# A change to a kernel

A Trainium2 kernel in raw Bass. Each change is traced through the code before it is run; then its result is given, and at the end why.

## The inputs

From the reference program:

~~~python
kernel_name = 'mk_gnn_preln_d1_gnn_r64_6adb9f'
_drawn_inputs = setup_inputs
def setup_inputs(seed: int=0):
    np.random.seed(seed)
    _w = jnp.asarray
    def _rec_inputs():
        import jax
        import jax.numpy as jnp
        _gk = jax.random.key(seed)
        x = -0.000202 + 1 * jax.random.normal(jax.random.fold_in(_gk, 1), (50000, 128), jnp.float32)
        src = jax.random.randint(jax.random.fold_in(_gk, 2), (12500,), 0, 50000, jnp.int32)
        dst = jax.random.randint(jax.random.fold_in(_gk, 3), (12500,), 0, 50000, jnp.int32)
        _o = jnp.argsort(dst, stable=True)
        src = src[_o]
        dst = dst[_o]
        return (x, src, dst)
    x, src, dst = _rec_inputs()
    def _L0_gnn_setup():
        import jax, jax.numpy as jnp
        import numpy as np
        N, E, D_IN, H, D_OUT = (50000, 25000, 128, 512, 128)
        def _gin_agg(x, edge_index):
            src, dst = (edge_index[0], edge_index[1])
            return x + jax.ops.segment_sum(x[src], dst, num_segments=N)
        key = jax.random.key(seed)
        ks = jax.random.split(key, 10)
        feature = jax.random.normal(ks[0], (N, D_IN), dtype=jnp.float32)
        edge_index = jax.random.randint(ks[1], (2, E), 0, N, dtype=jnp.int64)
        def lin(k, fan_in, fan_out):
            kw, kb = jax.random.split(k)
            bound = 1.0 / np.sqrt(fan_in)
            w = jax.random.uniform(kw, (fan_in, fan_out), jnp.float32, -bound, bound)
            b = jax.random.uniform(kb, (fan_out,), jnp.float32, -bound, bound)
            return (w, b)
        w1, b1 = lin(ks[2], D_IN, H)
        w2, b2 = lin(ks[3], H, H)
        w3, b3 = lin(ks[4], H, H)
        w4, b4 = lin(ks[5], H, D_OUT)
        return {'feature': feature, 'edge_index': edge_index, 'w1': w1, 'b1': b1, 'w2': w2, 'b2': b2, 'w3': w3, 'b3': b3, 'w4': w4, 'b4': b4}
    _L0_gnn_all = _L0_gnn_setup()
    _L0_gnn_in = {k: v for k, v in _L0_gnn_all.items() if k in ('w1', 'b1', 'w2', 'b2', 'w3', 'b3', 'w4', 'b4')}
    del _L0_gnn_all
    return {'x': x, 'src': src, 'dst': dst, 'L0_gnn_w1': _L0_gnn_in['w1'], 'L0_gnn_b1': _L0_gnn_in['b1'], 'L0_gnn_w2': _L0_gnn_in['w2'], 'L0_gnn_b2': _L0_gnn_in['b2'], 'L0_gnn_w3': _L0_gnn_in['w3'], 'L0_gnn_b3': _L0_gnn_in['b3'], 'L0_gnn_w4': _L0_gnn_in['w4'], 'L0_gnn_b4': _L0_gnn_in['b4']}
def setup_inputs(seed=0):
    import zlib
    import numpy as np
    out = dict(_drawn_inputs(seed))
    spreads = {}
    factors = {'L0_gnn_b1': 8.0, 'L0_gnn_b2': 7.789, 'L0_gnn_b3': 5.893}
    for name, (base, spread) in spreads.items():
        noise = np.random.default_rng([zlib.crc32(name.encode()), seed]).standard_normal(out[name].shape)
        drawn = base * np.exp(spread * noise) if base else spread * noise
        out[name] = jnp.asarray(drawn.astype(out[name].dtype))
    for name, factor in factors.items():
        out[name] = (out[name] * factor).astype(out[name].dtype)
    return out
~~~

## The kernel

This version passes the check below. Parts that the changes do not touch are left out, as marked.

~~~python
from contextlib import ExitStack
import concourse.bass as bass
from concourse import mybir
P = 128
ROWS = 512
SUB = ROWS // P
EPS = 1e-5
F32 = mybir.dt.float32
F32R = mybir.dt.float32r
I32 = mybir.dt.int32
ALU = mybir.AluOpType
ACT = mybir.ActivationFunctionType
def wait(engine, sem, value):
    if isinstance(value, int) and value <= 0:
        return
    engine.wait_ge(sem, value)
def gnn_kernel(nc, x, src, dst, w1, b1, w2, b2, w3, b3, w4, b4, out):
    N, D = x.shape
    E = src.shape[0]
    H = w1.shape[1]
    KC = H // P
    T = -(-N // ROWS)
    TE = -(-E // P)
    TE2 = TE + TE % 2
    TE4 = (TE + 2 + 3) // 4 * 4
    LAST_E = E - (TE - 1) * P
    TRASH = N
# ... lines 28 to 35 stand in the diff
    agg_table = nc.dram_tensor("agg_table", [SUM_ROWS, D], F32).ap()
    key_rows = nc.dram_tensor("key_rows", [TE4 * P], F32).ap()
    win_rows = nc.dram_tensor("win_rows", [TE4 * P], F32).ap()
    ctx = ExitStack()
    with ctx:
        def sb(name, shape, dt=F32):
            return ctx.enter_context(nc.sbuf_tensor(name, shape, dt))
        def sem(name):
            return ctx.enter_context(nc.semaphore(name))
        w_hi = {n: sb(f"w{n}_hi", [P, s], F32R) for n, s in ((1, H), (2, KC * H), (3, KC * H), (4, KC * D))}
        w_lo = {n: sb(f"w{n}_lo", [P, s], F32R) for n, s in ((1, H), (2, KC * H), (3, KC * H), (4, KC * D))}
        NB = 3 * KC + 1
        b_nat = sb("b_nat", [NB, P])
        b_cols = sb("b_cols", [P, NB])
        b1_col, b2_col, b3_col = (b_cols[:, k * KC:(k + 1) * KC] for k in range(3))
        b4_col = b_cols[:, 3 * KC:NB]
        b3_row = sb("b3_row", [P, H])
# ... lines 53 to 58 stand in the diff
        agg_in = sb("agg_in", [P, 2, SUB * D])
        h0 = sb("h0", [P, 2, SUB * D])
        hT_hi = sb("hT_hi", [P, 2, ROWS], F32R)
        hT_lo = sb("hT_lo", [P, 2, ROWS], F32R)
# ... lines 63 to 77 left out
        key_all = sb("key_all", [P, TE4])
        win_all = sb("win_all", [P, TE4])
        edge_no = sb("edge_no", [P, TE4])
        src_f = sb("src_f", [P, TE4])
        src_all = sb("src_all", [P, TE4], I32)
        dst_all = sb("dst_all", [P, TE4], I32)
        from_all = sb("from_all", [P, TE4], I32)
        rep_all = sb("rep_all", [P, TE4], I32)
        nat = sb("nat", [P, 6, P])
        nat_i = sb("nat_i", [P, 2, P], I32)
        bad = sb("bad", [P, 4])
# ... lines 89 to 94 stand in the diff
        from_f = sb("from_f", [P, TE4])
        trash = sb("trash", [P, 1])
        e_key = sb("e_key", [P, 2])
        e_cnt = sb("e_cnt", [P, 3])
        e_from = [sb(f"e_from{q}", [P, 1], I32) for q in range(4)]
        e_dst = [sb(f"e_dst{q}", [P, 1], I32) for q in range(4)]
        e_rep = [sb(f"e_rep{q}", [P, 1], I32) for q in range(4)]
        e_row = sb("e_row", [P, 4, P])
        e_eq = sb("e_eq", [P, 2, 3, P], F32R)
        e_junk = sb("e_junk", [P, P])
# ... lines 105 to 121 left out
        f_res = [h0[:, 0, q * D:(q + 1) * D] for q in range(2)]
        f_out = [x_res[:, 0, q * D:(q + 1) * D] for q in range(2)]
        c_tot = agg_in[:, 0, :]
        w_raw = {1: x_res[:, 0, :], 2: z_out[:, 0, :], 3: z_out[:, 1, :], 4: x_res[:, 1, :]}
# ... lines 126 to 141 stand in the diff
        e_summed, e_sum_ready = sem("e_summed"), sem("e_sum_ready")
        scattered = [sem(f"scattered{q}") for q in range(2)]
        x_loaded = [sem(f"x_loaded{q}") for q in range(2)]
# ... lines 145 to 157 left out
        waited = sem("waited")
# ... lines 159 to 172 left out
        def apart(engine):
            engine.sem_inc(waited, 1)
        def node_rows(table, n):
            base = N - ROWS if isinstance(n, int) and n == T - 1 else n * ROWS
            return table[bass.ds(base, ROWS), :].rearrange("(p j) f -> p (j f)", j=SUB)
        def filled(n, q):
            return 8 * (n - q) + 16
        def node_loop(engine, body):
            for i in range(FIRST, LOOP0):
                body(i, i % 2)
            with engine.Fori(LOOP0, LOOP1, 2) as i:
                body(i, LOOP0 % 2)
                body(i + 1, 1 - LOOP0 % 2)
            for i in range(LOOP1, T + 3):
# ... lines 187 to 204 stand in the diff
            if o_exists(o) and (not isinstance(o, int) or o >= E0):
                with engine.If(general_case < 1):
# ... lines 207 to 212 stand in the diff
            return not isinstance(e, int) or 0 <= e < TE4
        def filled4(n, r):
            return 4 * (n - r) + 16
        def quad_loop(engine, body):
# ... lines 217 to 224 left out
        def is_general(engine):
            engine.wait_ge(setup_done, 1)
            return engine.value_load(general_i[0:1, 0:1], min_val=0, max_val=1)
# ... lines 228 to 232 left out
        def tail_sync(sp):
            general_case = is_general(sp)
            with sp.If(general_case > 0):
                sp.dma_start(z_sums.rearrange("(p r) f -> p r f", p=P),
                             zeros[:, None, 0:H].broadcast_to([P, SUM_ROWS // P, H])).then_inc(c_zeroed, 16)
                def key_load(o):
                    sp.wait_ge(c_idx, o + 1)
                    sp.dma_start(e_row[:, 0, :], key_rows[None, bass.ds(o * P, P)].broadcast_to([P, P]))\
# ... lines 241 to 246 stand in the diff
                    wait(sp, t_eq, s - 3)
                    sp.dma_start(e_row[:, r, :], win_rows[None, bass.ds(s * P, P)].broadcast_to([P, P]))\
                      .then_inc(t_row[r], 16)
            quad_loop(sp, step)
        def tail_pool(pool):
            for n in (T - 2, T - 1):
                pool.wait_ge(out_stored[n % 2], filled(n, n % 2))
                pool.wait_ge(z_stored[n % 2], filled(n, n % 2))
            def step(s, r, summed):
# ... lines 256 to 283 left out
            general_case = is_general(pool)
            with pool.If(general_case > 0):
                def add(o):
# ... lines 287 to 303 left out
        def tail_act(act):
            general_case = is_general(act)
            with act.If(general_case > 0):
                def add(o):
# ... lines 308 to 312 left out
            def step(s, r):
                if t_exists(s):
                    act.wait_ge(t_g[r], filled4(s, r))
                    wait(act, t_sum_ps, s - 2)
                    act.activation(g_hi[r], g_in[r], ACT.Copy).then_inc(t_hi, 1)
                e, q = s - 2, r % 2
                if t_exists(e):
                    act.wait_ge(t_tr_ps, e + 1)
                    wait(act, t_o_ps, e - 1)
                    act.activation(f_hi[q], X[q][:, :], ACT.Relu).then_inc(t_a_hi, 1)
            quad_loop(act, step)
        def tail_dve(dve):
            general_case = is_general(dve)
            with dve.If(general_case > 0):
                def add(o):
# ... lines 328 to 383 left out
        def tail_pe(pe, product):
            general_case = is_general(pe)
            with pe.If(general_case > 0):
                def add(o):
# ... lines 388 to 392 left out
            def step(s, r):
                q = r % 2
                e = s - 2
                if t_exists(e):
                    pe.wait_ge(t_pre, e + 1)
                    wait(pe, t_a_lo, e - 1)
                    for c in range(KC):
                        last = pe.transpose(X[q][:, c * P:(c + 1) * P], f_pre[q][:, c * P:(c + 1) * P], ident[:, :])
                    last.then_inc(t_tr_ps, 1)
                e = s - 3
                if t_exists(e):
                    pe.wait_ge(t_a_lo, e + 1)
                    wait(pe, t_res, e - 1)
                    product(X[3 - q][:, 0:D], lambda a, k: (f_hi, f_lo)[a][1 - q][:, k * P:(k + 1) * P],
                            lambda b, k: (w_hi, w_lo)[b][4][:, k * D:(k + 1) * D], KC).then_inc(t_o_ps, 1)
                e = s - 1
                if t_exists(e):
                    pe.wait_ge(t_lo, s + 1 if t_exists(s) else TE4)
                    pe.wait_ge(t_eq, e + 1)
                    wait(pe, t_sum, e - 1)
                    blocks = [d for d in (-1, 0, 1) if t_exists(e + d)]
                    for d in blocks:
                        for m, part in enumerate((g_hi, g_lo)):
                            last = pe.matmul(Y[1 - q][:, :], e_eq[:, 1 - q, d + 1, :], part[(r + 3 + d) % 4],
                                             start=(d == blocks[0] and m == 0), stop=(d == blocks[-1] and m == 1))
                    last.then_inc(t_sum_ps, 1)
            quad_loop(pe, step)
        @block.sync
        def _(sp):
            sp.wait_ge(pool_const, 2)
            for k, table in enumerate((dst, src)):
                sp.dma_start(nat_i[0:TE - 1, k, :], table[0:(TE - 1) * P].rearrange("(t c) -> t c", c=P))\
# ... lines 425 to 451 stand in the diff
            def load_agg(n, q):
                wait(sp, hT_ps, n - 1)
                o = min(n + LAG, TE2 - 1) if isinstance(n, int) else n + LAG
                odd = o % 2 if isinstance(n, int) else q
                sp.wait_ge(scattered[odd], filled(o, odd))
                sp.dma_start(agg_in[:, q, :], node_rows(agg_table, n)).then_inc(agg_loaded[q], 16)
            def store_z(n, q):
                sp.wait_ge(z_copied, SUB * (n + 1))
                if isinstance(n, int) and n == T - 1:
                    sp.wait_ge(z_stored[1 - q], filled(T - 2, 1 - q))
                sp.dma_start(node_rows(z_table, n), z_out[:, q, :]).then_inc(z_stored[q], 16)
            def load_res(n, q):
                wait(sp, out_stored[q], filled(n, q) - 16)
                sp.dma_start(x_res[:, q, :], node_rows(x, n)).then_inc(res_loaded[q], 16)
            def store_out(n, q):
                sp.wait_ge(out_ready, n + 1)
                if isinstance(n, int) and n == T - 1:
                    sp.wait_ge(out_stored[1 - q], filled(T - 2, 1 - q))
                sp.dma_start(node_rows(out, n), x_res[:, q, :]).then_inc(out_stored[q], 16)
# ... lines 471 to 480 stand in the diff
                if exists(i + 3):
                    load_agg(i + 3, 1 - q)
                if exists(i - 3):
                    store_out(i - 3, 1 - q)
# ... lines 485 to 487 left out
        def _(pool):
            pool.iota(nat_i[0:TE4, 0, :], pattern=[[1, P]], base=N - (TE - 1) * P, channel_multiplier=P)\
                .then_inc(pool_const, 1)
            pool.memset(nat_i[0:TE4, 1, :], 0).then_inc(pool_const, 1)
# ... lines 492 to 512 stand in the diff
                wait(pool, e_nmr, o - 1)
# ... lines 514 to 530 stand in the diff
                pool.tensor_tensor(rstd[:, q, :], mv[:, q, :, 1], half_neg[:, 0:SUB], ALU.pow).then_inc(root_ready, 1)
            def node_add(n, q):
                pool.wait_ge(h0_ready, n + 1)
                pool.wait_ge(agg_loaded[q], filled(n, q))
                pool.tensor_tensor(agg_in[:, q, :], agg_in[:, q, :], h0[:, q, :], ALU.add).then_inc(h1_ready, 1)
            def low_h2(n, c, q):
# ... lines 537 to 543 stand in the diff
                if exists(i):
# ... lines 545 to 570 stand in the diff
                act.activation(e_h[:, q, :], e_x[:, q, :], ACT.Relu, bias=e_rstd[:, q, 1:2], scale=e_rstd[:, q, 0:1])\
                   .then_inc(e_h_ready, 1)
                act.wait_ge(e_h_ready, o + 1)
                wait(act, e_summed, o - 1)
                act.activation(e_h_hi[:, q, :], e_h[:, q, :], ACT.Copy).then_inc(e_hi_ready, 1)
            def edge_sum(o, q):
                act.wait_ge(e_summed, o + 1)
                wait(act, scattered[q], filled(o, q) - 16)
                act.activation(e_sum[:, q, :], HB[:, 0:D], ACT.Copy).then_inc(e_sum_ready, 1)
# ... lines 580 to 586 stand in the diff
                for j in (2 * half, 2 * half + 1):
                    last = act.activation(h0[:, q, j * D:(j + 1) * D], x_in[:, q, j * D:(j + 1) * D], ACT.Relu,
# ... lines 589 to 591 left out
            def upper_hT(n, q):
                act.wait_ge(hT_ps, n + 1)
                wait(act, l1_ps, KC * (n - 1))
                act.activation(hT_hi[:, q, :], HB[:, :], ACT.Copy).then_inc(hT_hi_ready, 1)
# ... lines 596 to 598 left out
            def upper_1(n, c, q):
                act.wait_ge(r1_ready, KC * n + c + 1)
                wait(act, l2_ps, KC * (n - 1))
                act.activation(a1_hi[:, q, c, :], L1B[:, :], ACT.Copy).then_inc(a1_hi_ready, 1)
# ... lines 603 to 624 left out
            def step(i, q):
# ... lines 626 to 656 left out
        def _(dve):
            chain = [0]
            def link(instruction):
# ... lines 660 to 728 stand in the diff
                dve.wait_ge(e_stat, 2 * o + 1)
                wait(dve, e_root, o - 1)
                apart(dve)
                dve.bn_aggr(e_mv[:, q, 0:2], e_bn[:, :]).then_inc(e_stat, 1)
                dve.wait_ge(e_stat, 2 * o + 2)
                dve.tensor_scalar(e_mv[:, q, 2:3], e_mv[:, q, 1:2], EPS, None, ALU.add).then_inc(e_var, 1)
            def edge_bias(o, q):
                dve.wait_ge(e_root, o + 1)
                wait(dve, e_h_ready, o - 1)
                dve.scalar_tensor_tensor(e_rstd[:, q, 1:2], e_mv[:, q, 0:1], -1.0, e_rstd[:, q, 0:1],
                                         ALU.mult, ALU.mult).then_inc(e_nmr, 1)
            def edge_low(o, q):
                dve.wait_ge(e_hi_ready, o + 1)
                wait(dve, e_summed, o - 1)
                dve.tensor_tensor(e_h_lo[:, q, :], e_h[:, q, :], e_h_hi[:, q, :].bitcast(F32), ALU.subtract)\
                   .then_inc(e_lo_ready, 1)
            def edge_norm(o, q):
# ... lines 746 to 752 stand in the diff
                    last = dve.bn_stats(bn[:, j, :], x_in[:, q, j * D:(j + 1) * D])
                last.then_inc(n_stat, 1)
# ... lines 755 to 762 left out
                dve.tensor_scalar(mv[:, q, :, 1], mv[:, q, :, 1], EPS, None, ALU.add).then_inc(var_ready, 1)
# ... lines 764 to 787 left out
            def copy_z(n, j, q):
                dve.wait_ge(z_ps, SUB * n + j + 1)
                wait(dve, zT_ps, KC * (n - 1))
                wait(dve, z_stored[q], filled(n, q) - 16)
# ... lines 792 to 796 left out
            def add_res(n, q):
                dve.wait_ge(o_ps, n + 1)
# ... lines 799 to 806 stand in the diff
                        low_1(i + 1, c, 1 - q)
                    if c == 0 and exists(i + 3):
# ... lines 809 to 834 left out
        def _(pe):
            PARTS = ((0, 0), (0, 1), (1, 0))
            def product(ps, left, right, ks):
                for k in range(ks):
                    for m, (a, b) in enumerate(PARTS):
                        last = pe.matmul(ps, left(a, k), right(b, k), start=(k == 0 and m == 0),
                                         stop=(k == ks - 1 and m == 2))
# ... lines 842 to 862 stand in the diff
                edge = min(n + E0, TE2 - 1) if isinstance(n, int) else n + E0
                pe.wait_ge(e_sum_ready, edge + 1)
                for j in range(SUB):
# ... lines 866 to 916 left out
            def step(i, q):
                if isinstance(i, int) and i == FIRST:
                    pe.wait_ge(w_low, 4)
                for c in range(KC):
                    if exists(i + 1):
                        layer1(i + 1, c, 1 - q)
                    if exists(i):
                        layer2(i, c, q)
                    if exists(i - 2):
                        transpose_z(i - 2, c, q)
                    if exists(i - 1):
                        layer3(i - 1, c, 1 - q)
                    if c == 0 and exists(i - 3):
                        layer4(i - 3, 3)
                    if c > 0 and exists(i - 2):
                        layer4(i - 2, c - 1)
                    if c == 1 and exists(i + 2):
                        transpose_in(i + 2, q)
                    if c == 2 and exists(i - 3):
                        transpose_out(i - 3, i + 3 if exists(i + 2) else T)
                    if c == 3:
                        newest = min(i, T + 2) - 3 if isinstance(i, int) else i - 3
                        edge_part(pe, general_case, edge_product(newest), i + E0 + 3, 1 - q)
# ... lines 940 to 957 left out
~~~

## The check

Each version is built for the chip and then run in the instruction-level simulator with its race detector on. The run must end, and the outputs must be finite and agree with the reference within bounds. A version can fail by a data race, a semaphore race, a deadlock, NaN or inf, wrong values, a read of memory that it has not written, or a refusal by the build. The simulator fills memory that was never written with NaN and refuses most reads of bytes that still belong to an earlier tile.

## Change 1, to the kernel above

~~~diff
--- before.py
+++ after.py
@@ -28,8 +28,13 @@
     SUM_ROWS = -(-(N + P) // P) * P
     E0, LAG = 4, 2
     FIRST, LOOP0 = -4, 4
-    LOOP1 = LOOP0 + (TE2 - (E0 + 4) - LOOP0) // 2 * 2
+    LEAD = 4
+    ZERO_FIRST = 2 * LEAD
+    ZERO_LATE = SUM_ROWS // ROWS - 2
+    AHEAD = ZERO_FIRST - FIRST
+    LOOP1 = LOOP0 + (ZERO_LATE - AHEAD - LOOP0) // 2 * 2
     assert D == P and H % P == 0 and SUB == KC == 4 and TE4 <= P and T >= 16 and TE4 >= 20
+    assert SUM_ROWS % ROWS == 0 and E0 <= LEAD and AHEAD >= E0 + 3 + LEAD and LOOP1 <= TE2 - (E0 + 4)
     assert LOOP0 + 2 <= LOOP1 <= T - 3 and TE2 + LAG <= T + E0 + 3 and (TE2 - E0) % 2 == 0
     z_table = nc.dram_tensor("z_table", [N, H], F32).ap()
     z_sums = nc.dram_tensor("z_sums", [SUM_ROWS, H], F32).ap()
@@ -53,6 +58,7 @@
         b4_row = sb("b4_row", [P, D])
         ident = sb("ident", [P, P])
         upper = sb("upper", [P, P])
+        shift_up = sb("shift_up", [P, P])
         ones = sb("ones", [P, P])
         zeros = sb("zeros", [P, ROWS])
         x_in = sb("x_in", [P, 2, SUB * D])
@@ -89,6 +95,8 @@
         general = sb("general", [P, 1])
         general_i = sb("general_i", [P, 1], I32)
         iota_nat = sb("iota_nat", [P, P], I32)
+        lane_nat = sb("lane_nat", [P, P], I32)
+        lane_col = sb("lane_col", [P, 1], I32)
         iota_col = sb("iota_col", [P, TE4], I32)
         half_neg = sb("half_neg", [P, SUB])
         dst_f = sb("dst_f", [P, TE4])
@@ -126,16 +134,22 @@
         banks = [ctx.enter_context(nc.psum_tensor(f"bank{i}", [P, 512], F32)) for i in range(8)]
         X, Y, HB, OB = banks[0:4], banks[4:6], banks[6], banks[7]
         L1B, ZTB, Z = banks[0], banks[1], banks[2:4]
-        edges_loaded, consts_loaded, w_loaded = sem("edges_loaded"), sem("consts_loaded"), sem("w_loaded")
+        edges_loaded, consts_loaded = sem("edges_loaded"), sem("consts_loaded")
+        w_loaded = {n: sem(f"w{n}_loaded") for n in range(1, 5)}
         biases_loaded, bias_tr, b_cols_ready = sem("biases_loaded"), sem("bias_tr"), sem("b_cols_ready")
         pool_const = sem("pool_const")
         w_split, w_low = sem("w_split"), sem("w_low")
         setup = sem("setup")
         edge_tr, rows_stored, shifted = sem("edge_tr"), sem("rows_stored"), sem("shifted")
+        rep_nat_ready, rep_tr, rep_ready = sem("rep_nat_ready"), sem("rep_tr"), sem("rep_ready")
+        p_row, p_link, p_done = sem("p_row"), sem("p_link"), sem("p_done")
         bad_ready, bad_sum = sem("bad_ready"), sem("bad_sum")
-        window_ready, setup_done, agg_zeroed = sem("window_ready"), sem("setup_done"), sem("agg_zeroed")
+        window_ready, setup_done = sem("window_ready"), sem("setup_done")
+        agg_zeroed, all_zeroed = sem("agg_zeroed"), sem("all_zeroed")
+        block_zeroed = [sem(f"block_zeroed{q}") for q in range(2)]
+        src_ready = sem("src_ready")
         row_loaded = [sem(f"row_loaded{q}") for q in range(2)]
-        e_idx, e_link, e_compared = sem("e_idx"), sem("e_link"), sem("e_compared")
+        e_compared = sem("e_compared")
         gathered = [sem(f"gathered{q}") for q in range(2)]
         e_stat, e_var, e_root, e_nmr = sem("e_stat"), sem("e_var"), sem("e_root"), sem("e_nmr")
         e_h_ready, e_hi_ready, e_lo_ready = sem("e_h_ready"), sem("e_hi_ready"), sem("e_lo_ready")
@@ -187,18 +201,20 @@
                 body(i, i % 2)
         def exists(n):
             return not isinstance(n, int) or 0 <= n < T
-        def edges_ahead(engine, first, rest):
-            for o in range(E0 + 1):
-                if o < E0:
-                    first(o, o % 2)
-                if o > 0:
-                    rest(o - 1, (o - 1) % 2)
+        def filled_zero(b):
+            return 8 * (b - ZERO_FIRST - b % 2) + 16
+        def edges_all(engine, first, rest, unrolled=False):
             general_case = is_general(engine)
             with engine.If(general_case > 0):
-                with engine.Fori(E0, TE2, 2) as o:
-                    for q in range(2):
-                        first(o + q, q)
-                        rest(o + q, q)
+                if unrolled:
+                    for o in range(E0, TE2):
+                        first(o, o % 2)
+                        rest(o, o % 2)
+                else:
+                    with engine.Fori(E0, TE2, 2) as o:
+                        for q in range(2):
+                            first(o + q, q)
+                            rest(o + q, q)
                 engine.wait_ge(e_sum_ready, TE2)
             return general_case
         def edge_part(engine, general_case, part, o, q):
@@ -207,6 +223,10 @@
                     part(o, q)
         def nothing(o, q):
             pass
+        def each_edge_tile(engine, body):
+            body(0)
+            with engine.Fori(1, TE2) as o:
+                body(o)
         def o_exists(o):
             return not isinstance(o, int) or 0 <= o < TE2
         def t_exists(e):
@@ -241,6 +261,8 @@
                       .then_inc(c_row, 16)
                 each_tile(sp, key_load)
                 sp.wait_ge(c_done, CHAIN_END)
+            sp.wait_ge(window_ready, 1)
+            sp.dma_start(win_rows.rearrange("(t c) -> t c", c=P), nat[0:TE4, 4, :]).then_inc(rows_stored, 16)
             sp.wait_ge(rows_stored, 32)
             def step(s, r):
                 if t_exists(s):
@@ -425,27 +447,39 @@
                   .then_inc(edges_loaded, 16)
                 sp.dma_start(nat_i[TE - 1:TE, k, 0:LAST_E], table[(TE - 1) * P:E].rearrange("(t c) -> t c", t=1))\
                   .then_inc(edges_loaded, 16)
-            sp.dma_start(w_raw[1], w1).then_inc(w_loaded, 16)
-            for n, table in ((2, w2), (3, w3), (4, w4)):
-                sp.dma_start(w_raw[n].rearrange("p (k n) -> p k n", k=KC), table.rearrange("(k p) n -> p k n", p=P))\
-                  .then_inc(w_loaded, 16)
-            sp.wait_ge(pool_const, 3)
-            sp.dma_start(agg_table.rearrange("(p r) f -> p r f", p=P),
-                         zeros[:, None, 0:D].broadcast_to([P, SUM_ROWS // P, D])).then_inc(agg_zeroed, 16)
-            sp.wait_ge(setup, 2)
+            sp.wait_ge(setup, 3)
             sp.dma_start(key_rows.rearrange("(t c) -> t c", c=P), nat[0:TE4, 0, :]).then_inc(rows_stored, 16)
+            for n in range(2):
+                sp.dma_start(x_in[:, n, :], node_rows(x, n)).then_inc(x_loaded[n], 16)
             sp.wait_ge(rows_stored, 16)
-            span = (TE4 - 2) * P
-            sp.dma_start(nat[0:TE4 - 2, 2, :], key_rows[1:1 + span].rearrange("(t c) -> t c", c=P)).then_inc(shifted, 16)
-            sp.dma_start(nat[0:TE4 - 2, 3, :], key_rows[P + 1:P + 1 + span].rearrange("(t c) -> t c", c=P))\
-              .then_inc(shifted, 16)
+            def row_load(o, slot):
+                return sp.dma_start(e_row[:, slot, :], key_rows[None, bass.ds(o * P, P)].broadcast_to([P, P]))
             def edge_load(o, q):
                 wait(sp, e_compared, o - 1)
-                sp.dma_start(e_row[:, q, :], key_rows[None, bass.ds(o * P, P)].broadcast_to([P, P]))\
-                  .then_inc(row_loaded[q], 16)
-            general_case = edges_ahead(sp, edge_load, nothing)
-            sp.wait_ge(window_ready, 1)
-            sp.dma_start(win_rows.rearrange("(t c) -> t c", c=P), nat[0:TE4, 4, :]).then_inc(rows_stored, 16)
+                row_load(o, q).then_inc(row_loaded[q], 16)
+            edge_load(0, 0)
+            edge_load(1, 1)
+            unsorted = is_general(sp)
+            with sp.If(unsorted > 0):
+                sp.wait_ge(pool_const, 3)
+                rows = (ZERO_LATE - ZERO_FIRST) * ROWS
+                sp.dma_start(agg_table[ZERO_FIRST * ROWS:ZERO_LATE * ROWS, :].rearrange("(p r) f -> p r f", p=P),
+                             zeros[:, None, 0:D].broadcast_to([P, rows // P, D])).then_inc(all_zeroed, 16)
+                def rep_load(o):
+                    wait(sp, p_done, o)
+                    row_load(o, 2).then_inc(p_row, 16)
+                each_edge_tile(sp, rep_load)
+            for o in range(2, E0):
+                edge_load(o, o % 2)
+            general_case = edges_all(sp, edge_load, nothing)
+            def zero_block(b, q):
+                wait(sp, block_zeroed[q], 8 * (b - ZERO_FIRST - q))
+                sp.dma_start(node_rows(agg_table, b), zeros[:, :]).then_inc(block_zeroed[q], 16)
+            def zero_and_load(o, q):
+                b = o - (E0 + 4) + AHEAD
+                if not isinstance(b, int) or b < ZERO_LATE:
+                    zero_block(b, q)
+                edge_load(o, q)
             def load_x(n, q):
                 wait(sp, h0_ready, n - 1)
                 sp.dma_start(x_in[:, q, :], node_rows(x, n)).then_inc(x_loaded[q], 16)
@@ -471,10 +505,10 @@
             def step(i, q):
                 if isinstance(i, int) and i == FIRST:
                     sp.wait_ge(w_low, 4)
-                edge_part(sp, general_case, edge_load, i + E0 + 4, q)
+                edge_part(sp, general_case, zero_and_load, i + E0 + 4, q)
                 if exists(i - 2):
                     store_z(i - 2, q)
-                if exists(i + 4):
+                if exists(i + 4) and not (isinstance(i, int) and i + 4 < 2):
                     load_x(i + 4, q)
                 if exists(i - 2):
                     load_res(i - 2, q)
@@ -492,21 +526,23 @@
             pool.memset(zeros[:, :], 0.0).then_inc(pool_const, 1)
             pool.memset(ones[:, :], 1.0).then_inc(pool_const, 1)
             pool.memset(ident[:, :], 0.0).then_inc(pool_const, 1)
-            pool.wait_ge(pool_const, 5)
+            pool.memset(shift_up[:, :], 0.0).then_inc(pool_const, 1)
+            pool.wait_ge(pool_const, 6)
             pool.affine_select(out=ident[:, :], in_=ident[:, :], compare_op=ALU.not_equal, fill=1.0, base=0,
+                               pattern=[[-1, P]], channel_multiplier=1).then_inc(pool_const, 1)
+            pool.affine_select(out=shift_up[:, :], in_=shift_up[:, :], compare_op=ALU.not_equal, fill=1.0, base=-1,
                                pattern=[[-1, P]], channel_multiplier=1).then_inc(pool_const, 1)
             pool.affine_select(out=upper[:, :], in_=ones[:, :], compare_op=ALU.is_gt, fill=0.0, base=0,
                                pattern=[[1, P]], channel_multiplier=-1).then_inc(pool_const, 1)
-            pool.iota(rep_all[:, :], pattern=[[0, TE4]], base=TRASH, channel_multiplier=1).then_inc(pool_const, 1)
+            pool.iota(lane_col[:, :], pattern=[[0, 1]], base=TRASH, channel_multiplier=1).then_inc(pool_const, 1)
+            pool.iota(lane_nat[0:TE4, :], pattern=[[1, P]], base=TRASH, channel_multiplier=0).then_inc(pool_const, 1)
             pool.iota(iota_nat[0:TE4, :], pattern=[[1, P]], base=0, channel_multiplier=P).then_inc(pool_const, 1)
             pool.iota(iota_col[:, :], pattern=[[P, TE4]], base=0, channel_multiplier=1).then_inc(pool_const, 1)
             pool.memset(half_neg[:, :], -0.5).then_inc(pool_const, 1)
             def gather(o, q):
-                pool.wait_ge(e_idx, o + 1)
                 wait(pool, e_h_ready, o - 1)
-                apart(pool)
                 pool.indirect_dma_start(e_x[:, q, :], None, x,
-                                        bass.IndirectOffsetOnAxis(ap=e_from[q][:, 0:1], axis=0))\
+                                        bass.IndirectOffsetOnAxis(ap=src_all[:, o:o + 1], axis=0))\
                     .then_inc(gathered[q], 16)
             def inverse_root(o, q):
                 pool.wait_ge(e_var, o + 1)
@@ -514,17 +550,39 @@
                 pool.tensor_tensor(e_rstd[:, q, 0:1], e_mv[:, q, 2:3], half_neg[:, 0:1], ALU.pow).then_inc(e_root, 1)
             def scatter(o, q):
                 pool.wait_ge(e_sum_ready, o + 1)
-                pool.wait_ge(e_link, 6 * o + 6)
-                if not isinstance(o, int) or o > 0:
+                if o > 0:
                     pool.wait_ge(scattered[1 - q], filled(o - 1, 1 - q))
                 apart(pool)
-                pool.indirect_dma_start(agg_table, bass.IndirectOffsetOnAxis(ap=e_rep[q][:, 0:1], axis=0),
+                pool.indirect_dma_start(agg_table, bass.IndirectOffsetOnAxis(ap=rep_all[:, o:o + 1], axis=0),
                                         e_sum[:, q, :], None, compute_op=ALU.add).then_inc(scattered[q], 16)
-            pool.wait_ge(agg_zeroed, 16)
-            def root_and_scatter(o, q):
+            def scatter_zeroed(o, q):
+                b = o + LEAD - 1
+                if ZERO_FIRST <= b < ZERO_LATE:
+                    pool.wait_ge(block_zeroed[b % 2], filled_zero(b))
+                scatter(o, q)
+            pool.wait_ge(src_ready, 1)
+            gather(0, 0)
+            gather(1, 1)
+            general_case = is_general(pool)
+            pool.wait_ge(rep_ready, 1)
+            pool.wait_ge(agg_zeroed, 32)
+            with pool.If(general_case > 0):
+                pool.wait_ge(p_done, TE2)
+                pool.wait_ge(all_zeroed, 16)
+            inverse_root(0, 0)
+            for o in range(1, E0 + 1):
+                if o < E0:
+                    inverse_root(o, o % 2)
+                scatter(o - 1, (o - 1) % 2)
+                if o < E0:
+                    gather(o + 1, (o + 1) % 2)
+            def rest_general(o, q):
                 inverse_root(o, q)
                 scatter(o, q)
-            general_case = edges_ahead(pool, gather, root_and_scatter)
+            def gather_general(o, q):
+                if o > E0:
+                    gather(o, q)
+            edges_all(pool, gather_general, rest_general, unrolled=True)
             def node_root(n, q):
                 pool.wait_ge(var_ready, n + 1)
                 wait(pool, nmr_ready, n - 1)
@@ -537,7 +595,7 @@
                 pool.wait_ge(h2_hi_ready, KC * n + c + 1)
                 pool.tensor_tensor(h2_lo[:, q, c, :], h2[:, c % 2, :], h2_hi[:, q, c, :].bitcast(F32), ALU.subtract)\
                     .then_inc(h2_lo_ready, 1)
-            def step(i, q):
+            def step(i, q, edges):
                 o = i + E0 + 3
                 if exists(i + 2):
                     node_add(i + 2, q)
@@ -545,26 +603,50 @@
                     low_h2(i, 0, q)
                 if exists(i + 3):
                     node_root(i + 3, 1 - q)
+                if edges and E0 <= o - 1 < TE2:
+                    scatter_zeroed(o - 1, q)
                 if exists(i):
                     low_h2(i, 1, q)
-                edge_part(pool, general_case, inverse_root, o, 1 - q)
+                if edges and E0 <= o < TE2:
+                    inverse_root(o, 1 - q)
                 if exists(i):
                     low_h2(i, 2, q)
                     low_h2(i, 3, q)
-                edge_part(pool, general_case, scatter, o, 1 - q)
-                edge_part(pool, general_case, gather, o + 1, q)
-            node_loop(pool, step)
+                if edges and E0 < o + 1 < TE2:
+                    gather(o + 1, q)
+            with pool.If(general_case > 0):
+                node_loop(pool, lambda i, q: step(i, q, False))
+            with pool.Else():
+                for i in range(FIRST, T + 3):
+                    step(i, i % 2, True)
             tail_pool(pool)
         @block.scalar
         def _(act):
+            def load_w(n, table):
+                if n == 1:
+                    act.dma_start(w_raw[n], table).then_inc(w_loaded[n], 16)
+                else:
+                    act.dma_start(w_raw[n].rearrange("p (k n) -> p k n", k=KC), table.rearrange("(k p) n -> p k n", p=P))\
+                       .then_inc(w_loaded[n], 16)
+            def split_w(n):
+                act.wait_ge(w_loaded[n], 16)
+                act.activation(w_hi[n][:, :], w_raw[n], ACT.Copy).then_inc(w_split, 1)
+            load_w(1, w1)
+            act.wait_ge(pool_const, 3)
+            act.dma_start(agg_table[0:ZERO_FIRST * ROWS, :].rearrange("(p r j) f -> p r (j f)", p=P, j=SUB),
+                          zeros[:, None, :].broadcast_to([P, ZERO_FIRST, ROWS])).then_inc(agg_zeroed, 16)
+            late = SUM_ROWS - ZERO_LATE * ROWS
+            act.dma_start(agg_table[ZERO_LATE * ROWS:SUM_ROWS, :].rearrange("(p r j) f -> p r (j f)", p=P, j=SUB),
+                          zeros[:, None, :].broadcast_to([P, late // ROWS, ROWS])).then_inc(agg_zeroed, 16)
+            load_w(2, w2)
             for at, table in ((0, b1), (KC, b2), (2 * KC, b3), (3 * KC, b4)):
                 rows = table.shape[0] // P
                 act.dma_start(b_nat[at:at + rows, :], table.rearrange("(c p) -> c p", p=P)).then_inc(biases_loaded, 16)
+            load_w(3, w3)
+            load_w(4, w4)
             act.dma_start(b3_row[:, :], b3[None, :].broadcast_to([P, H])).then_inc(consts_loaded, 16)
             act.dma_start(b4_row[:, :], b4[None, :].broadcast_to([P, D])).then_inc(consts_loaded, 16)
-            act.wait_ge(w_loaded, 64)
-            for n in range(1, 5):
-                act.activation(w_hi[n][:, :], w_raw[n], ACT.Copy).then_inc(w_split, 1)
+            split_w(1)
             def edge_h(o, q):
                 act.wait_ge(e_nmr, o + 1)
                 wait(act, e_lo_ready, o - 1)
@@ -580,7 +662,12 @@
             def h_and_sum(o, q):
                 edge_h(o, q)
                 edge_sum(o, q)
-            general_case = edges_ahead(act, nothing, h_and_sum)
+            for o in range(E0):
+                h_and_sum(o, o % 2)
+                if o % 2 == 1:
+                    split_w(2 + o // 2)
+            split_w(4)
+            general_case = edges_all(act, nothing, h_and_sum)
             def norm(n, q, half):
                 act.wait_ge(nmr_ready, n + 1)
                 wait(act, h1_ready, n - 1)
@@ -660,69 +747,78 @@
                 chain[0] += 1
                 instruction.then_inc(setup, 1)
                 dve.wait_ge(setup, chain[0])
+            dve.wait_ge(pool_const, 14)
+            link(dve.tensor_copy(nat[0:TE4, 5, :], lane_nat[0:TE4, :]))
+            link(dve.tensor_copy(trash[:, :], lane_col[:, :]))
             dve.wait_ge(edges_loaded, 64)
             link(dve.tensor_copy(nat[0:TE4, 0, :], nat_i[0:TE4, 0, :]))
             link(dve.tensor_copy(nat[0:TE4, 1, :], nat_i[0:TE4, 1, :]))
-            dve.wait_ge(pool_const, 11)
-            link(dve.tensor_copy(trash[:, :], rep_all[:, 0:1]))
+            link(dve.tensor_tensor(nat[0:TE4, 2, 1:P], nat[0:TE4, 0, 1:P], nat[0:TE4, 0, 0:P - 1], ALU.is_gt))
+            link(dve.tensor_tensor(nat[0:TE4, 2, 0:1], nat[0:TE4, 0, 0:1], nat[0:TE4, 0, 0:1], ALU.is_equal))
             dve.wait_ge(edge_tr, 2)
+            link(dve.tensor_copy(src_f[:, :], X[1][:, 0:TE4]))
+            dve.tensor_copy(src_all[:, :], src_f[:, :]).then_inc(src_ready, 1)
             link(dve.tensor_copy(key_all[:, :], X[0][:, 0:TE4]))
-            link(dve.tensor_copy(src_f[:, :], X[1][:, 0:TE4]))
-            link(dve.tensor_copy(src_all[:, :], src_f[:, :]))
-            dve.wait_ge(bias_tr, 1)
-            dve.tensor_copy(b_cols[:, :], X[3][:, 0:NB]).then_inc(b_cols_ready, 1)
-            for n in range(1, 5):
+            R = TE4 - 2
+            link(dve.tensor_tensor(nat[0:R, 4, 0:P - 1], nat[0:R, 0, 0:P - 1], nat[0:R, 0, 1:P], ALU.is_gt))
+            dve.wait_ge(edge_tr, 3)
+            link(dve.tensor_tensor(nat[0:R, 4, P - 1:P], nat[0:R, 0, P - 1:P], X[2][0:R, 0:1], ALU.is_gt))
+            link(dve.tensor_tensor(from_f[:, 0:R], key_all[:, 0:R], key_all[:, 1:R + 1], ALU.is_ge))
+            link(dve.reduce_sum(bad[:, 1:2], from_f[:, 0:R], axis=mybir.AxisListType.X))
+            link(dve.tensor_copy(bad[:, 2:3], iota_col[:, 0:1]))
+            link(dve.tensor_scalar(bad[:, 2:3], bad[:, 2:3], float(ROWS), float(-LAG * ROWS), ALU.mult, ALU.add))
+            link(dve.tensor_tensor(bad[0:R, 3:4], bad[0:R, 2:3], nat[0:R, 0, 0:1], ALU.is_gt))
+            link(dve.tensor_tensor(nat[0:R, 4, 0:1], nat[0:R, 4, 0:1], bad[0:R, 3:4], ALU.add))
+            link(dve.tensor_scalar(bad[:, 2:3], bad[:, 2:3], float((LEAD + LAG) * ROWS), None, ALU.add))
+            link(dve.tensor_tensor(bad[0:R, 3:4], nat[0:R, 0, P - 1:P], bad[0:R, 2:3], ALU.is_ge))
+            link(dve.tensor_tensor(nat[0:R, 4, 0:1], nat[0:R, 4, 0:1], bad[0:R, 3:4], ALU.add))
+            dve.reduce_sum(bad[0:R, 0:1], nat[0:R, 4, :], axis=mybir.AxisListType.X).then_inc(bad_ready, 1)
+            link(dve.tensor_tensor(nat[0:TE4, 3, :], nat[0:TE4, 0, :], nat[0:TE4, 5, :], ALU.subtract))
+            link(dve.tensor_tensor(nat[0:TE4, 3, :], nat[0:TE4, 3, :], nat[0:TE4, 2, :], ALU.mult))
+            dve.tensor_tensor(nat[0:TE4, 3, :], nat[0:TE4, 3, :], nat[0:TE4, 5, :], ALU.add).then_inc(rep_nat_ready, 1)
+            dve.wait_ge(bad_sum, 1)
+            link(dve.tensor_scalar(general[:, :], X[2][:, 1:2], 1.0, None, ALU.min))
+            dve.tensor_copy(general_i[:, :], general[:, :]).then_inc(setup_done, 1)
+            dve.wait_ge(rep_tr, 1)
+            dve.tensor_copy(rep_all[:, :], Y[0][:, 0:TE4]).then_inc(rep_ready, 1)
+            def window_tables():
+                link(dve.tensor_copy(nat[0:TE4, 5, :], iota_nat[0:TE4, :]))
+                link(dve.tensor_tensor(nat[0:TE4, 5, :], nat[0:TE4, 5, :], nat[0:TE4, 0, :], ALU.subtract))
+                dve.scalar_tensor_tensor(nat[0:TE4, 4, :], nat[0:TE4, 5, :], general[0:TE4, 0:1], nat[0:TE4, 0, :],
+                                         ALU.mult, ALU.add).then_inc(window_ready, 1)
+                link(dve.tensor_copy(win_all[:, :], iota_col[:, :]))
+                link(dve.tensor_tensor(win_all[:, :], win_all[:, :], key_all[:, :], ALU.subtract))
+                link(dve.scalar_tensor_tensor(win_all[:, :], win_all[:, :], general[:, 0:1], key_all[:, :],
+                                              ALU.mult, ALU.add))
+                link(dve.scalar_tensor_tensor(dst_f[:, :], key_all[:, :], float(N), key_all[:, :], ALU.is_lt, ALU.mult))
+                link(dve.tensor_copy(dst_all[:, :], dst_f[:, :]))
+                link(dve.tensor_tensor(from_f[:, :], dst_f[:, :], src_f[:, :], ALU.subtract))
+                link(dve.scalar_tensor_tensor(from_all[:, :], from_f[:, :], general[:, 0:1], src_f[:, :],
+                                              ALU.mult, ALU.add))
+            def low_w(n):
                 dve.wait_ge(w_split, n)
                 dve.tensor_tensor(w_lo[n][:, :], w_raw[n], w_hi[n][:, :].bitcast(F32), ALU.subtract)\
                    .then_inc(w_low, 1)
-            dve.wait_ge(shifted, 32)
-            R = TE4 - 2
-            link(dve.tensor_tensor(nat[0:R, 2, :], nat[0:R, 0, :], nat[0:R, 2, :], ALU.is_gt))
-            link(dve.tensor_tensor(nat[0:R, 3, :], nat[0:R, 0, :], nat[0:R, 3, :], ALU.is_ge))
-            link(dve.tensor_tensor(nat[0:R, 2, :], nat[0:R, 2, :], nat[0:R, 3, :], ALU.add))
-            link(dve.tensor_copy(bad[:, 2:3], iota_col[:, 0:1]))
-            link(dve.tensor_scalar(bad[:, 2:3], bad[:, 2:3], float(ROWS), float(-LAG * ROWS), ALU.mult, ALU.add))
-            link(dve.tensor_tensor(bad[0:R, 3:4], bad[0:R, 2:3], nat[0:R, 0, 0:1], ALU.is_gt))
-            link(dve.tensor_tensor(nat[0:R, 2, 0:1], nat[0:R, 2, 0:1], bad[0:R, 3:4], ALU.add))
-            dve.reduce_sum(bad[0:R, 0:1], nat[0:R, 2, :], axis=mybir.AxisListType.X).then_inc(bad_ready, 1)
-            dve.wait_ge(bad_sum, 1)
-            link(dve.tensor_scalar(general[:, :], X[2][:, 0:1], 1.0, None, ALU.min))
-            dve.tensor_copy(general_i[:, :], general[:, :]).then_inc(setup_done, 1)
-            link(dve.tensor_copy(nat[0:TE4, 5, :], iota_nat[0:TE4, :]))
-            link(dve.tensor_tensor(nat[0:TE4, 5, :], nat[0:TE4, 5, :], nat[0:TE4, 0, :], ALU.subtract))
-            link(dve.scalar_tensor_tensor(nat[0:TE4, 4, :], nat[0:TE4, 5, :], general[0:TE4, 0:1], nat[0:TE4, 0, :],
-                                          ALU.mult, ALU.add))
-            dve.tensor_copy(bad[:, 1:2], general[:, :]).then_inc(window_ready, 1)
-            link(dve.tensor_copy(win_all[:, :], iota_col[:, :]))
-            link(dve.tensor_tensor(win_all[:, :], win_all[:, :], key_all[:, :], ALU.subtract))
-            link(dve.scalar_tensor_tensor(win_all[:, :], win_all[:, :], general[:, 0:1], key_all[:, :],
-                                          ALU.mult, ALU.add))
-            link(dve.scalar_tensor_tensor(dst_f[:, :], key_all[:, :], float(N), key_all[:, :], ALU.is_lt, ALU.mult))
-            link(dve.tensor_copy(dst_all[:, :], dst_f[:, :]))
-            link(dve.tensor_tensor(from_f[:, :], dst_f[:, :], src_f[:, :], ALU.subtract))
-            link(dve.scalar_tensor_tensor(from_all[:, :], from_f[:, :], general[:, 0:1], src_f[:, :],
-                                          ALU.mult, ALU.add))
+            unsorted = is_general(dve)
+            with dve.If(unsorted > 0):
+                dve.wait_ge(rep_ready, 1)
+                def first_of_key(o):
+                    key = key_all[:, bass.ds(o, 1)]
+                    dve.wait_ge(p_row, 16 * (o + 1))
+                    dve.scalar_tensor_tensor(e_junk[:, :], e_row[:, 2, :], key, upper[:, :],
+                                             ALU.is_equal, ALU.mult, accum_out=e_cnt[:, 0:1]).then_inc(p_link, 1)
+                    dve.tensor_tensor(e_cnt[:, 1:2], trash[:, :], key, ALU.subtract).then_inc(p_link, 1)
+                    dve.wait_ge(p_link, 3 * o + 2)
+                    dve.scalar_tensor_tensor(e_cnt[:, 2:3], e_cnt[:, 0:1], 1.0, e_cnt[:, 1:2], ALU.min, ALU.mult)\
+                       .then_inc(p_link, 1)
+                    dve.wait_ge(p_link, 3 * o + 3)
+                    dve.tensor_tensor(rep_all[:, bass.ds(o, 1)], e_cnt[:, 2:3], key, ALU.add).then_inc(p_done, 1)
+                each_edge_tile(dve, first_of_key)
             def edge_index(o, q):
-                wait(dve, gathered[q], filled(o, q) - 16)
-                dve.tensor_copy(e_from[q][:, :], src_all[:, bass.ds(o, 1)]).then_inc(e_idx, 1)
-                dve.tensor_copy(e_key[:, q:q + 1], key_all[:, bass.ds(o, 1)]).then_inc(e_link, 1)
-                dve.wait_ge(e_link, 6 * o + 1)
                 dve.wait_ge(row_loaded[q], filled(o, q))
                 wait(dve, e_summed, o - 1)
-                dve.tensor_scalar(e_eq[:, q, 0, :], e_row[:, q, :], e_key[:, q:q + 1], None, ALU.is_equal)\
-                   .then_inc(e_link, 1)
-                dve.scalar_tensor_tensor(e_junk[:, :], e_row[:, q, :], e_key[:, q:q + 1], upper[:, :],
-                                         ALU.is_equal, ALU.mult, accum_out=e_cnt[:, 0:1]).then_inc(e_compared, 1)
-                dve.tensor_tensor(e_cnt[:, 1:2], trash[:, :], e_key[:, q:q + 1], ALU.subtract).then_inc(e_link, 1)
-                dve.wait_ge(e_link, 6 * o + 3)
-                dve.wait_ge(e_compared, o + 1)
-                dve.scalar_tensor_tensor(e_cnt[:, 2:3], e_cnt[:, 0:1], 1.0, e_cnt[:, 1:2], ALU.min, ALU.mult)\
-                   .then_inc(e_link, 1)
-                dve.wait_ge(e_link, 6 * o + 4)
-                wait(dve, scattered[q], filled(o, q) - 16)
-                dve.tensor_tensor(e_rep[q][:, :], e_cnt[:, 2:3], e_key[:, q:q + 1], ALU.add).then_inc(e_link, 1)
-                dve.wait_ge(e_link, 6 * o + 5)
-                dve.tensor_copy(rep_all[:, bass.ds(o, 1)], e_rep[q][:, :]).then_inc(e_link, 1)
+                dve.tensor_scalar(e_eq[:, q, 0, :], e_row[:, q, :], key_all[:, bass.ds(o, 1)], None, ALU.is_equal)\
+                   .then_inc(e_compared, 1)
             def edge_stats(o, q):
                 dve.wait_ge(gathered[q], filled(o, q))
                 dve.bn_stats(e_bn[:, :], e_x[:, q, :]).then_inc(e_stat, 1)
@@ -746,7 +842,17 @@
                 edge_stats(o, q)
                 edge_bias(o, q)
                 edge_low(o, q)
-            general_case = edges_ahead(dve, edge_index, edge_norm)
+            for o in range(E0 + 1):
+                if o < E0:
+                    edge_index(o, o % 2)
+                if o > 0:
+                    edge_norm(o - 1, (o - 1) % 2)
+                if o > 1:
+                    low_w(o - 1)
+            low_w(4)
+            dve.wait_ge(bias_tr, 1)
+            dve.tensor_copy(b_cols[:, :], X[3][:, 0:NB]).then_inc(b_cols_ready, 1)
+            general_case = edges_all(dve, edge_index, edge_norm)
             def norm(n, q):
                 dve.wait_ge(x_loaded[q], filled(n, q))
                 for j in range(SUB):
@@ -799,8 +905,9 @@
                 dve.wait_ge(res_loaded[q], filled(n, q))
                 dve.tensor_tensor(x_res[:, q, :], x_res[:, q, :], HB[:, :], ALU.add).then_inc(out_ready, 1)
             def step(i, q):
-                if isinstance(i, int) and i == FIRST:
+                if isinstance(i, int) and i == LOOP0 - 1:
                     dve.wait_ge(consts_loaded, 32)
+                    window_tables()
                 o = i + E0 + 3
                 for c in range(KC):
                     if exists(i + 1):
@@ -842,21 +949,28 @@
                 return last
             W = {n: (w_hi[n], w_lo[n]) for n in range(1, 5)}
             HT, A1, H2, A3 = (hT_hi, hT_lo), (a1_hi, a1_lo), (h2_hi, h2_lo), (a3_hi, a3_lo)
-            pe.wait_ge(pool_const, 6)
-            pe.wait_ge(setup, 2)
+            pe.wait_ge(pool_const, 8)
+            pe.wait_ge(setup, 4)
+            pe.transpose(X[1][:, 0:TE4], nat[0:TE4, 1, :], ident[0:TE4, 0:TE4]).then_inc(edge_tr, 1)
             pe.transpose(X[0][:, 0:TE4], nat[0:TE4, 0, :], ident[0:TE4, 0:TE4]).then_inc(edge_tr, 1)
-            pe.transpose(X[1][:, 0:TE4], nat[0:TE4, 1, :], ident[0:TE4, 0:TE4]).then_inc(edge_tr, 1)
-            pe.wait_ge(biases_loaded, 64)
-            pe.transpose(X[3][:, 0:NB], b_nat[:, :], ident[0:NB, 0:NB]).then_inc(bias_tr, 1)
+            pe.matmul(X[2][0:TE4, 0:1], shift_up[0:TE4, 0:TE4], nat[0:TE4, 0, 0:1], start=True, stop=True)\
+              .then_inc(edge_tr, 1)
             pe.wait_ge(bad_ready, 1)
-            pe.matmul(X[2][:, 0:1], ones[0:TE4 - 2, :], bad[0:TE4 - 2, 0:1], start=True, stop=True).then_inc(bad_sum, 1)
+            pe.matmul(X[2][:, 1:2], ones[0:TE4 - 2, :], bad[0:TE4 - 2, 0:1], start=True, stop=False)
+            pe.matmul(X[2][:, 1:2], ones[:, :], bad[:, 1:2], start=False, stop=True).then_inc(bad_sum, 1)
+            pe.wait_ge(rep_nat_ready, 1)
+            pe.transpose(Y[0][:, 0:TE4], nat[0:TE4, 3, :], ident[0:TE4, 0:TE4]).then_inc(rep_tr, 1)
             def edge_step(o, q):
                 pe.wait_ge(e_lo_ready, o + 1)
-                pe.wait_ge(e_link, 6 * o + 2)
+                pe.wait_ge(e_compared, o + 1)
                 wait(pe, e_sum_ready, o)
                 pe.matmul(HB[:, 0:D], e_eq[:, q, 0, :], e_h_hi[:, q, :], start=True, stop=False)
                 pe.matmul(HB[:, 0:D], e_eq[:, q, 0, :], e_h_lo[:, q, :], start=False, stop=True).then_inc(e_summed, 1)
-            general_case = edges_ahead(pe, nothing, edge_step)
+            for o in range(E0):
+                edge_step(o, o % 2)
+            pe.wait_ge(biases_loaded, 64)
+            pe.transpose(X[3][:, 0:NB], b_nat[:, :], ident[0:NB, 0:NB]).then_inc(bias_tr, 1)
+            general_case = edges_all(pe, nothing, edge_step)
             def transpose_in(n, q):
                 pe.wait_ge(h1_ready, n + 1)
                 wait(pe, out_ready, n - 5)
~~~

### Trace

1. The diff, hunk by hunk.
- Constants: LEAD, ZERO_FIRST, ZERO_LATE, AHEAD, a new LOOP1 and asserts.
- SBUF: `shift_up`, `lane_nat`, `lane_col` added, about 1 KiB per partition.
- Semaphores: `w_loaded` per weight, plus `rep_*`, `p_*`, `block_zeroed`, `all_zeroed`, `src_ready`; `e_idx` and `e_link` go.
- `edges_ahead` becomes `edges_all`, with hand-written prologues; `each_edge_tile` added.
- SP: the `win_rows` store moves to the tail, weight and zero DMAs leave, the first two x loads move early, `zero_and_load` added.
- Pool: constants, gather from `src_all`, scatter by `rep_all`, an If/Else around the node loop.
- ACT: weight, bias and edge-zero DMAs, spread splits.
- DVE: a new setup chain, `first_of_key`, `window_tables`, a shorter `edge_index`, `consts_loaded` at LOOP0 - 1.
- PE: reordered transposes, the shift matmul, a two-part bad sum, the rep transpose, a late bias transpose.

2. Constants. N=50000 and E=12500 give T=98, TE=TE2=98, TE4=100, SUM_ROWS=50176=98*512. Then ZERO_FIRST=8, ZERO_LATE=96, AHEAD=12, LOOP1=4+80=84. The asserts read 12>=11, 84<=90, 6<=84<=95, 100<=105. All hold.

3. Zeroing coverage. ACT clears blocks 0..7 ([128,8,512]) and 96..97 ([128,2,512]), 32 on `agg_zeroed`. SP has o=i+8 and b=o+4=i+12: i=-4 gives 8, i=3 gives 15, the loop i=4..83 gives 16..95, i=84 gives 96 and is skipped. Parity of b equals q. `filled_zero`: b=8 and b=9 give 16, b=10 gives 32. Every block is cleared once.

4. Can a scatter land before its block is cleared? The flag adds `nat[0:R,0,P-1:P]` >= (lane+4)*512, so without the flag tile o reaches at most block o+3. `scatter_zeroed(o)` waits block o+3: o=5 waits 8, o=92 waits 95, and earlier blocks were waited for by earlier scatters. Tiles 0..3 stay below block 7. Trash rows 50000..50127 are in block 97, covered by `pool.wait_ge(agg_zeroed, 32)`. Accumulating DMAs stay serial through `scattered[1 - q]`. The sorted keys average 512 rows per tile with drift of a few hundred, so the flag stays 0.

5. Pool constants. Iota and memset of `nat_i` are 1, 2; zeros 3, ones 4, ident 5, shift_up 6, selects 7, 8, upper 9, lane_col 10, lane_nat 11, iota_nat 12, iota_col 13, half_neg 14. The waits 3, 6, 8 and 14 each cover what follows them.

6. DVE chain. Links 1..4 are nat5, trash, nat0, nat1. SP waits `setup` 3 and stores nat0; PE waits 4 and transposes nat1 and nat0. `shift_up` is one where p=c+1, so the matmul gives row m the first key of tile m+1, read after `edge_tr` 3 for rows 0..97. Row 97 compares 50127 with 50128: not bad. `key_all[:, 0:R]` against `[:, 1:R+1]` is finite in all 128 lanes.

7. The bad sum. PE waits `bad_ready`, which comes after the DVE read of X[2] column 0. The first matmul has start=True, the second accumulates in the same column over the same quadrants, as the Trainium skill on PSUM requires. `bad[:, 1:2]` is written on all lanes by a linked reduce. No bank is shared at that moment.

8. rep values. nat3=(key-lane)*first+lane, with lane=50000+c and `first` true for column 0 or a rise. In tile 97 the pad keys are 50000+c for c>=84 and duplicates go to 50000+c, so no index repeats in a tile. Columns 98 and 99 now hold keys 50128 and up instead of trash rows. Do they escape bounds in the tail? `out` has N rows, so the former 50000+lane was already outside it; the tail scatter lines are left out. Edge scatters stop at column 97. This remains a residual risk only.

9. Pool prologue. gather(0), gather(1); then root(0), root(1), scatter(0), gather(2), root(2), scatter(1), gather(3), root(3), scatter(2), gather(4), scatter(3). In the loop `E0 < o + 1` gives gather(5) at i=-3, root(4) at i=-3, scatter(4) at i=-2, scatter(97) at i=91. None is missed or doubled. The general path skips gather(4) by `if o > E0`.

10. Does the interleaving lock? ACT: tiles 0, 1, split 2, tiles 2, 3, split 3, split 4. DVE: low_w(1) after norm(1), low_w(2) after norm(2), low_w(3), low_w(4) after norm(3). Split 3 needs e_summed 4, which needs norm(3), and that precedes low_w(3). `edge_sum(2)` needs scatter(0), which needs e_sum_ready 1. SP edge_load(2) waits `e_compared` 1 and the flag; both arrive from setup. No cycle forms.

11. Steady state. At step i Pool scatters i+6, needing the ACT sum from step i-1. SP load_agg(i+3) needs scatter i+5 from Pool step i-1, whose block i+8 was cleared at SP step i-4. PE transpose_in(i+2) needs sum i+6, and ACT's sum i+6 needs scatter i+4. Each reaches backward. At the start, load_agg(0) at i=-3 needs scatter 2, from the prologue.

12. Buffer reuse. `e_eq` slot q waits `e_summed` o-1; `e_row` waits `e_compared` o-1; PE waits `e_compared` o+1. `e_x` waits `e_h_ready` o-1, so tile o-2 is done. SP waits `w_low` 4 before x_res, which holds `w_raw`, is refilled. The early x loads give `x_loaded` 16 each, and load_x(2) reaches 32. X[3] is read into `b_cols` before DVE starts any node `norm`, so later PE writes of bank 3 depend on later DVE work.

13. Moved waits. `rows_stored` gets 16+16 before `sp.wait_ge(rows_stored, 32)`. `window_tables` runs once, at i=3. `consts_loaded` is now also waited at i=3: would `b3_row` be read earlier by DVE? The node path has `b3_col` for the bias after the transpose, and z rows must stay unbiased to be summed; the row forms fit the tail. The reading lines are left out.

14. Legality. `key_all[:, bass.ds(o, 1)]` becomes a pointer scalar at a register offset, where a copy to `e_key` stood; the Trainium skill on the Vector engine allows [P, 1] scalars and does not say that a register offset is barred. `pool.Else()` directly follows its If. Offset columns `src_all[:, o:o+1]` have integer o, one index per partition. All are plausible, none is proven.

15. Weighing: the riskiest new access is the SP zeroing of agg_table blocks beside accumulating scatters. It is closed by the LEAD test in the flag and `pool.wait_ge(block_zeroed[b % 2], filled_zero(b))`. What remains is build acceptance of the register scalar and Else, and unseen tail lines. The forecast is a pass.

Verdict before the run: it passes the check (chance of passing: 76 in 100).

### Result

The version passed the check.

## Why change 1 passed

A near version failed with a data race:

~~~text
RaceCondition: Single-core race (core 0)
WRITE(nat) without proper synchronization with prior op READ(nat) that updates rows_stored to 16, but this WRITE only waited on rows_stored >= 0. The prior op is SDMA packets on HWDGE queue of SP (qSPDynamicHW) engines 0,1,2,3,4,5,6,7,8,9 (#4 on engine 0).
Prior Instruction I-58 :  SP DMACopy wait:S[setup]>=1 out=[dt.float32@key_rows_set:[[128, 100], [1, 128]]] in=[dt.float32@nat_set:[[768, 100], [1, 128]]] queue=qSPDynamicHW mode=Copy oob_is_err=True cce_op=AluOpType.bypass single_packet=False ant_dge_precooked=True  update:S[rows_stored]+=16
[cut]
~~~

From that version to this one:

~~~diff
--- before.py
+++ after.py
@@ -448,5 +448,5 @@
                 sp.dma_start(nat_i[TE - 1:TE, k, 0:LAST_E], table[(TE - 1) * P:E].rearrange("(t c) -> t c", t=1))\
                   .then_inc(edges_loaded, 16)
-            sp.wait_ge(setup, 1)
+            sp.wait_ge(setup, 3)
             sp.dma_start(key_rows.rearrange("(t c) -> t c", c=P), nat[0:TE4, 0, :]).then_inc(rows_stored, 16)
             for n in range(2):
~~~

Hunk 15 puts two copies in front of the key conversion. In the `link` chain on `setup`, `nat[0:TE4, 5, :]` is 1, `trash[:, :]` is 2, `nat[0:TE4, 0, :]` is 3 and `nat[0:TE4, 1, :]` is 4. Before the change the key copy was link 1.

SP stores `nat[0:TE4, 0, :]` into `key_rows`, so the store has to follow link 3. `sp.wait_ge(setup, 3)` in hunk 8 does that. No later printed line writes slot 0 of `nat`, so nothing after the store has to wait for its read.

The near version had `sp.wait_ge(setup, 1)` instead, which covers only the lane copy into slot 5. The message names the store I-58, with `wait:S[setup]>=1`, reading `nat` into `key_rows`. The writing instruction is cut off; it is likely the DVE copy `nat[0:TE4, 0, :]`, which waits for `edges_loaded` and never for `rows_stored`.

The rule comes from the message: a write to bytes that an earlier DMA reads has to be ordered after that read, for example by a wait on that DMA's semaphore, unless the DMA already waits for the write, as it does here. That the near version could send bytes of slot 0 from before the key conversion to `key_rows` follows from the code; the message reports only the race, not wrong values.

On a chip. No chip run of this version is shown, and a pass in the simulator leaves that open.

The trace in hindsight. The forecast was right. Step 6 decided it, with "Links 1..4 are nat5, trash, nat0, nat1" and "SP waits `setup` 3 and stores nat0"; the count is correct, though step 15 ranked the zeroed blocks as riskier.

One false statement: step 10 says "both arrive from setup", but `e_compared` 1 comes from `edge_index(0)`, which follows the DVE setup. The absence of a cycle there stands.

Step 11 guessed the step of the ACT sum; steps 8 and 13 rested on left-out tail and bias lines, and step 14 on builder behaviour. The result settles step 14's doubts about the register-offset scalar and `pool.Else()`, and the early read asked about in step 13. It does not settle the general branch or the values in columns 98 and 99 if that branch alone uses them.

To carry over. When links are put at the head of a counted semaphore chain, recount each consumer's wait against the link that writes its bytes. Include DMAs issued from another queue that read one slot of a shared tensor.
